# A change to a kernel

A Trainium2 kernel in raw Bass. Each change is traced through the code before it is run; then its result is given, and at the end why.

## The inputs

From the reference program:

~~~python
kernel_name = 'mk_xattn_ffn_d2_seqx_r8_7f0c51'
~~~

The reference program's inputs, by name, type and shape:

~~~text
x: float32 [32, 128, 128]
ctx_1024: float32 [32, 77, 128]
mask_1x1xSxS2_ik0: int32 [1, 1, 128, 77]
L0_xattn_wq: float32 [1024, 128]
L0_xattn_wk: float32 [256, 128]
L0_xattn_wv: float32 [256, 128]
L0_xattn_wo: float32 [128, 1024]
L0_xattn_q_norm_w: float32 [64]
L0_xattn_k_norm_w: float32 [64]
L0_ffn_wg: float32 [8, 128]
L0_ffn_w1: float32 [8, 256, 128]
L0_ffn_w3: float32 [8, 256, 128]
L0_ffn_w2: float32 [8, 128, 256]
L1_xattn_w_q: float32 [128, 128]
L1_xattn_w_k: float32 [128, 128]
L1_xattn_w_v: float32 [128, 128]
L1_xattn_w_o: float32 [128, 128]
L1_ffn_wqkv: float32 [2, 128, 1536]
L1_ffn_q_scale: float32 [2, 64]
L1_ffn_k_scale: float32 [2, 64]
L1_ffn_wo: float32 [2, 512, 128]
L1_ffn_ln_g: float32 [2, 128]
L1_ffn_ln_b: float32 [2, 128]
L1_ffn_w1: float32 [2, 128, 682]
L1_ffn_b1: float32 [2, 682]
L1_ffn_w2: float32 [2, 341, 128]
L1_ffn_b2: float32 [2, 128]
~~~

## The kernel

This version passes the check below. Parts that the changes do not touch are left out, as marked.

~~~python
from contextlib import ExitStack
import numpy as np
import concourse.bass as bass
from concourse import mybir
F32 = mybir.dt.float32
F32R = mybir.dt.float32r
BF16 = mybir.dt.bfloat16
I32 = mybir.dt.int32
ALU = mybir.AluOpType
ACT = mybir.ActivationFunctionType
AX = mybir.AxisListType
NB = 32
T = 128
D = 128
SK = 77
# ... lines 16 to 18 left out
H1, DH1 = 16, 8
# ... lines 20 to 34 left out
    def b(self, lag):
        if self.static and not 0 <= self.i - lag < self.n:
            return None
        return self.i - lag
    def m(self, lag, size):
        return (self.phase - lag) % size
    def seen(self, lag):
        return not self.static or self.i >= lag
    def upto(self, lag, base=0):
# ... lines 44 to 54 left out
def past(b):
    return type(b) is not int or b >= 0
def count(b, j=1, k=1, base=0):
    return (b + base) * k + j
def program(nc, out, x_in, ctx_in, mask_in, wq0_in, wkv0_in, wo0_in, nrm0_in, wg_in, w1e_in, w3e_in, w2e_in,
            l1_in, wqkv_in, qks_in, wol_in, lng_in, w1l_in, b1l_in, w2l_in,
            ident_in, band_in, rot_in, keyi_in, head_in):
    with ExitStack() as ctx:
        def sem(name):
            return ctx.enter_context(nc.semaphore(name))
        first = (nc.sbuf_base + 31) // 32 * 32
        room = [first]
        def at(name, shape, dt=F32):
            size = 2 if dt == BF16 else 4
            for n in shape[1:]:
                size *= n
            t = nc.alloc_sbuf_tensor_at(name, shape, dt, offset=room[0])
            room[0] += (size + 31) // 32 * 32
            assert room[0] <= nc.sbuf_usable_end, name
            return t
        R = [ctx.enter_context(nc.psum_tensor(f"slot{i}", [128, 2, 512], F32)) for i in range(4)]
        def bank(k):
            return R[k // 2][:, k % 2, :]
        X = at("X", [128, NB, D])
        mv = at("mv", [128, NB, 2])
        agg = at("agg", [128, ST, 2])
        eps = at("eps", [128, ST, 2])
        rs = at("rs", [128, NB])
        ident = at("ident", [128, 128])
        identb = at("identb", [128, 128], BF16)
        band = at("band", [128, 128])
# ... lines 86 to 92 stand in the diff
        nrm0 = at("nrm0", [128, 2])
        st = at("st", [128, ST, 6])
        stage = at("stage", [128, 2, 2048])
        wol = at("wol", [128, DEPTH, 4, 128])
        w2l = at("w2l", [128, DEPTH, 3, 128])
        lng = at("lng", [128, DEPTH, 2])
        b1l = at("b1l", [128, DEPTH, 6])
        rot = at("rot", [128, 2, 2, 64])
        qks = at("qks", [128, DEPTH, 2, 2, 64])
        T1 = at("T1", [128, DEPTH, 2, 64])
        T2 = at("T2", [128, DEPTH, 2, 64])
        attentions = room[0]
        wq0 = [at(f"wq0{p}", [128, H0 * DH0], F32R) for p in "hl"]
        wkv0 = [at(f"wkv0{p}", [128, 512], F32R) for p in "hl"]
        wo0 = at("wo0", [128, 8, 128])
        l1 = at("l1", [128, 4, 128])
        wgs = [at(f"wg{p}", [128, NE], F32R) for p in "hl"]
        wg = at("wg", [128, NE])
        experts = room[0]
        w1e = [at(f"w1e{p}", [128, 2048], F32R) for p in "hl"]
        w3e = [at(f"w3e{p}", [128, 2048], F32R) for p in "hl"]
        w2e = [at(f"w2e{p}", [128, NCH, 128], F32R) for p in "hl"]
# ... lines 115 to 147 left out
        a["sum"] = at("a_sum", [128, 16])
        a["rc"] = at("a_rc", [128, 16])
        a["pT"] = at("a_pT", [128, 16, 128])
# ... lines 151 to 153 left out
        g_["xn"] = at("b_xn", [128, GB, 128])
        g_["xT"] = [at(f"b_xT{p}", [128, 2, 512], F32R) for p in "hl"]
        g_["wt"] = at("b_wt", [128, 2, GB, NE])
        g_["wb"] = at("b_wb", [128, 2, 512])
        g_["s"] = at("b_s", [128, 2, 512])
        g_["sp"] = at("b_sp", [128, 2, 512])
        g_["g"] = at("b_g", [128, 4, 512])
        g_["gs"] = [at(f"b_g{p}", [128, 4, 512], F32R) for p in "hl"]
        g_["yT"] = at("b_yT", [128, 512])
        for n in ("m", "s", "rc", "m1", "k1", "m2", "k2", "dn", "rd"):
            g_["r" + n] = at("b_r" + n, [128, GB])
        for n in ("l", "e", "p", "q", "k", "o", "q2", "e2", "k2", "o2", "t"):
            g_["R" + n] = at("b_R" + n, [128, GB, NE])
        room[0] = ctx_end
        c_ = {}
        c_["xn"] = at("ac_xn", [128, 2, 128])
        c_["xT"] = at("c_xT", [128, 2, 128])
        c_["c"] = at("c_c", [128, 4, SK])
        c_["qT"] = [at(f"c_qT{p}", [128, 2, 128], F32R) for p in "hl"]
        c_["kh"] = at("c_kh", [128, SK], F32R)
        c_["kl"] = at("c_kl", [128, SK])
        c_["kb"] = [at(f"c_kb{p}", [128, 2, 4, SK], F32R) for p in "hl"]
# ... lines 176 to 181 stand in the diff
        room[0] = weights_end
        Z = at("Z", [128, NB, D])
        d = {}
        d["v1"] = at("d_v1", [128, 4, HL, 65])
        d["hT"] = [at(f"d_hT{p}", [128, 2, 128], F32R) for p in "hl"]
        d["z"] = at("d_zx", [128, 4, 128])
        both = room[0]
        d["sq"] = at("d_sq", [128, 1024])
        d["ss"] = at("d_ss", [128, 2, 16])
        d["vv"] = at("d_vv", [128, 2, 16])
        d["r"] = at("d_r", [128, 2, 16])
        d["A"] = at("d_A", [128, 2, 1024])
        d["B"] = at("d_B", [128, 2, 1024])
        d["qT"] = at("d_qT", [128, 8, 128])
        d["nm"] = at("d_nm", [128, 8])
        d["p"] = at("d_p", [128, 2, 8, 128])
        d["pT"] = at("d_pT", [128, 8, 128])
        d["rc"] = at("d_rc", [128, 8])
        d["on"] = at("d_on", [128, 2, 512])
        d["oT"] = at("d_oT", [128, 4, 128])
        room[0] = both
        f = {}
# ... lines 204 to 210 left out
        def S(name):
            if name not in made:
                made[name] = sem(name)
            return made[name]
        def load(e):
# ... lines 216 to 221 left out
            e.dma_start(X[:, 0:NB // 2, :], x_in[:, 0:half].rearrange("p (b d) -> p b d", d=D)).then_inc(S("x0_in"), 16)
            for dst, src in ((ident, ident_in), (band, band_in), (mask, mask_in), (nrm0, nrm0_in), (wg, wg_in)):
                laid(dst, src, "const_in")
            laid(ctx_sb, ctx_in, "ctx_in")
            e.dma_start(X[:, NB // 2:NB, :], x_in[:, half:2 * half].rearrange("p (b d) -> p b d", d=D)).then_inc(S("x1_in"), 16)
# ... lines 227 to 232 left out
        N_CONST, N_LATE = 5, 10
        def split_act(e):
            for n, (dst, w) in enumerate(((wq0[0][:], 1024), (wkv0[0][:], 512))):
                e.wait_ge(S(f"stage{n}_in"), 16)
                e.activation(dst, stage[:, n, 0:w], ACT.Copy).then_inc(S("high"), 1)
            e.wait_ge(S("const_in"), 16 * N_CONST)
            e.activation(wgs[0][:], wg[:], ACT.Copy).then_inc(S("high"), 1)
            e.activation(identb[:], ident[:], ACT.Copy).then_inc(S("high"), 1)
            for k in range(4):
                e.activation(bandb[:, k, :], band[:], ACT.Copy).then_inc(S("high"), 1)
        expert_weights = (w1e, w3e, w2e)
        def flat(w):
            return w[:] if len(w.shape) == 2 else w[:].rearrange("p a b -> p (a b)")
        def split_expert_act(e, n):
            e.wait_ge(S(f"stage{n % 2}_in"), 32 + 16 * (n // 2))
            e.activation(flat(expert_weights[n][0]), stage[:, n % 2, :], ACT.Copy).then_inc(S("high"), 1)
        def split_expert_dve(e, n):
            hi, lo = expert_weights[n]
            e.wait_ge(S("high"), 8 + n + 1)
            e.tensor_tensor(flat(lo), stage[:, n % 2, :], flat(hi).bitcast(F32), ALU.subtract).then_inc(S("split"), 1)
        def split_dve(e):
            e.memset(eps[:, :, 0:1], 0.0).then_inc(S("eps"), 1)
# ... lines 255 to 261 stand in the diff
                e.tensor_tensor(lo[:], stage[:, n, 0:w], hi[:].bitcast(F32), ALU.subtract).then_inc(S("split"), 1)
            e.wait_ge(S("high"), 3)
            e.tensor_tensor(wgs[1][:], wg[:], wgs[0][:].bitcast(F32), ALU.subtract).then_inc(S("split"), 1)
            e.tensor_scalar(maskb[:], mask[:].unsqueeze(1).to_broadcast([128, 4, SK]), 0.0, BAND, ALU.is_equal, ALU.mult)\
# ... lines 266 to 274 stand in the diff
            for u in range(ST):
                e.bn_stats(st[:, u, :], X[:, b + u, :]).then_inc(S("stat0"), 1)
            for u in range(ST):
                e.wait_ge(S("stat0"), b + u + 1)
                e.bn_aggr(agg[:, u, :], st[:, u, :]).then_inc(S("stat"), 1)
            e.wait_ge(S("stat"), b + ST)
            e.tensor_tensor(mv[:, b:b + ST, :], agg[:], eps[:], ALU.add).then_inc(S("var0"), 1)
        def first_roots(e, n):
            b = n * ST
            e.wait_ge(S("var0"), n + 1)
            e.tensor_tensor(rs[:, b:b + ST], mv[:, b:b + ST, 1:2].rearrange("p a b -> p (a b)"),
                            nhalf[:, 0:ST], ALU.pow).then_inc(S("rs"), 1)
        def start_pool(e):
            e.wait_ge(S("eps"), 3)
            first_roots(e, 0)
        def rows(ap, b):
            return ap[:, bass.ds(b, 1), :]
        def apart(e):
            e.sem_inc(S("apart"), 1)
        def passes(e, o, ws, xs):
            e.matmul(o, ws[1], xs[0], start=True, stop=False)
            e.matmul(o, ws[0], xs[1], start=False, stop=False)
# ... lines 297 to 303 stand in the diff
                    if it.seen(4):
                        e.wait_ge(S("ac_oTe"), it.upto(4))
                    if it.static:
                        if it.seen(2):
                            e.wait_ge(S("ac_v"), it.upto(2))
                    e.wait_ge(S("a_q"), count(b))
                    for c in range(8):
                        mm = e.transpose(R[1][:, c // 4, 128 * (c % 4):128 * (c % 4) + 128],
                                         a["q"][:, 128 * c:128 * c + 128], ident[:])
                    mm.then_inc(S("a_qT"), 1)
                b = it.b(1)
                if b is not None:
                    p = it.m(1, 2)
                    if it.seen(5):
                        e.wait_ge(S("ac_add"), it.upto(5))
                    if it.static:
                        if it.seen(2):
                            e.wait_ge(S("a_q"), it.upto(2))
                    if it.seen(1):
                        e.wait_ge(S("ac_xl"), it.upto(1))
                    if it.seen(2):
                        e.wait_ge(S("a_kTe"), it.upto(2))
                    e.wait_ge(S("ac_xl"), count(b))
# ... lines 327 to 331 left out
                if b is not None:
                    for half, slot in ((0, 2), (1, 3)):
# ... lines 334 to 336 left out
                        else:
                            if it.seen(3):
                                e.wait_ge(S("ac_expb"), it.upto(3))
                        e.wait_ge(S(("ac_na", "ac_nb")[half]), count(b))
                        for c in range(8):
                            h = 8 * half + 4 * (c // 4) + 2 * (c % 2) + c // 2 % 2
                            mm = e.transpose(R[slot][0:SK, c // 4, 128 * (c % 4):128 * (c % 4) + 128], a["p"][:, h, :], ident[:])
# ... lines 344 to 368 left out
                if b is not None:
# ... lines 370 to 378 left out
                    for g in range(HK0):
                        for odd in range(2):
                            mm = e.matmul(R[1][64 * odd:64 * odd + 64, g // 2, 256 * (g % 2):256 * (g % 2) + 256],
                                          a["v"][0:SK, it.m(3, 4), DH0 * g:DH0 * g + DH0],
                                          a["pT"][0:SK, 4 * g + 2 * odd:4 * g + 2 * odd + 2, :].rearrange("p a b -> p (a b)"),
                                          start=True, stop=True)
                    mm.then_inc(S("ac_PV"), 1)
# ... lines 386 to 389 left out
                if b is not None:
                    e.wait_ge(S("ac_xn"), count(b))
                    e.transpose(R[0][:, 1, 384:512], a["xn"][:, it.m(0, 2), :], ident[:]).then_inc(S("ac_xTp"), 1)
                b = it.b(1)
                if b is not None:
                    e.wait_ge(S("a_kn"), count(b))
                    for c in range(4):
                        mm = e.transpose(R[0][:, 1, SK * c:SK * c + SK],
                                         a["kn"][0:SK, c, :, :].rearrange("p a b -> p (a b)"), ident[0:SK, 0:SK])
# ... lines 399 to 413 left out
        def a_scalar(e):
            def body(it):
# ... lines 416 to 420 left out
                if b is not None:
                    e.wait_ge(S("a_projq"), count(b))
                    if past(b - 1):
# ... lines 424 to 426 left out
                if b is not None:
                    e.wait_ge(S("ac_PTa"), count(b))
                    e.activation(a["pT"][0:SK, 0:8, :].rearrange("p (a c) t -> p a (c t)", a=2), R[2][0:SK, :, :], ACT.Copy)\
                        .then_inc(S("ac_pTa"), 1)
                b = it.b(1)
                if b is not None:
                    e.wait_ge(S("a_kv"), count(b))
                    if past(b - 1):
# ... lines 435 to 437 left out
                    if past(b - 1):
# ... lines 439 to 445 left out
                if b is not None:
                    e.wait_ge(S("ac_PV"), count(b))
# ... lines 448 to 450 left out
                if b is not None:
                    e.wait_ge(S("a_nmb"), count(b))
                    exponentials(e, a, 3, 1, 4, SK, S("ac_expb"), a["rq"][:, it.m(2, 2), :])
# ... lines 454 to 462 left out
        def normalize(e, t, h, nk):
            p = t["p"][:, h, :]
            return e.tensor_tensor(p, p, t["rc"][:, h].unsqueeze(2).to_broadcast([128, h.stop - h.start, nk]), ALU.mult)
# ... lines 466 to 468 left out
        def a_vector(e):
            e.wait_ge(S("rs"), 1)
            def largest(b, it, half, slot):
# ... lines 472 to 474 left out
                e.tensor_reduce(a["mx"][:, h], s, AX.X, ALU.max, negate=True).then_inc(S(("ac_mxa", "ac_mxb")[half]), 1)
# ... lines 476 to 479 left out
            def sums(b, half):
                h = slice(8 * half, 8 * half + 8)
                e.wait_ge(S(("ac_expa", "ac_expb")[half]), count(b))
                e.tensor_reduce(a["sum"][:, h], a["p"][:, h, :], AX.X, ALU.add).then_inc(S(("ac_suma", "ac_sumb")[half]), 1)
                e.wait_ge(S(("ac_suma", "ac_sumb")[half]), count(b))
                e.reciprocal(a["rc"][:, h], a["sum"][:, h]).then_inc(S(("ac_rca", "ac_rcb")[half]), 1)
            def body(it):
                b = it.b(0)
                if b is not None:
                    layernorm(e, X, a["xn"], b, it.m(0, 2)).then_inc(S("ac_xn"), 1)
                b = it.b(3)
                if b is not None:
                    e.wait_ge(S("ac_PTb"), count(b))
                    e.tensor_copy(a["pT"][0:SK, 8:16, :].rearrange("p (a c) t -> p a (c t)", a=2), R[3][0:SK, :, :])\
# ... lines 494 to 498 left out
                if b is not None:
                    e.wait_ge(S("a_sqk"), count(b))
                    e.tensor_reduce(a["ssk"][0:SK, :], a["sqk"][0:SK, :].rearrange("p (h d) -> p h d", d=DH0),
                                    AX.X, ALU.add).then_inc(S("a_redk"), 1)
                    e.wait_ge(S("a_redk"), count(b))
                    e.tensor_scalar(a["vvk"][0:SK, :], a["ssk"][0:SK, :], 1.0 / DH0, RMS_EPS, ALU.mult, ALU.add)\
                        .then_inc(S("a_vvk"), 1)
                    e.wait_ge(S("a_sq"), count(b))
                    e.tensor_reduce(a["ssq"][:], a["sq"][:].rearrange("p (h d) -> p h d", d=DH0), AX.X, ALU.add)\
# ... lines 508 to 512 left out
                if b is not None:
                    e.wait_ge(S("a_redq"), count(b))
                    if past(b - 1):
                        e.wait_ge(S("a_rq"), count(b - 1))
                    e.tensor_scalar(a["vvq"][:], a["ssq"][:], 1.0 / DH0, RMS_EPS, ALU.mult, ALU.add)\
# ... lines 518 to 539 left out
                if b4 is not None:
                    e.wait_ge(S("ac_wo"), count(b4))
                    e.tensor_tensor(rows(X, b4), rows(X, b4), R[0][:, 0:1, 0:128], ALU.add).then_inc(S("ac_add"), 1)
# ... lines 543 to 547 left out
                if b4 is not None:
                    e.wait_ge(S("ac_add"), count(b4))
                    apart(e)
                    e.bn_stats(st[:, 0, :], rows(X, b4)).then_inc(S("ac_bn"), 1)
# ... lines 552 to 560 left out
        def stats_tail(e, b, bn, ag, vs, k=1, j=0, base=0):
            e.wait_ge(bn, count(b, j + 1, k, base))
            apart(e)
            e.bn_aggr(agg[:, 0, :], st[:, 0, :]).then_inc(ag, 1)
            e.wait_ge(ag, count(b, j + 1, k, base))
            e.tensor_tensor(rows(mv, b), agg[:, 0:1, :], eps[:, 0:1, :], ALU.add).then_inc(vs, 1)
        def root(e, b):
            apart(e)
            return e.tensor_tensor(rs[:, bass.ds(b, 1)], mv[:, bass.ds(b, 1), 1:2].rearrange("p a b -> p (a b)"),
                                   nhalf[:, 0:1], ALU.pow)
        def a_pool(e):
            e.wait_ge(S("ctx_in"), 16)
            def body(it):
# ... lines 574 to 577 left out
                if b is not None:
                    e.wait_ge(S("a_kr"), count(b))
                    if past(b - 1):
# ... lines 581 to 585 left out
                    if past(b - 1):
                        e.wait_ge(S("a_kT"), count(b - 1))
                    e.tensor_tensor(a["kn"][0:SK, :, :, :],
                                    a["kr"][0:SK, :].rearrange("p (h d) -> p h d", d=DH0).unsqueeze(2).to_broadcast([SK, 4, 2, DH0]),
                                    a["rk"][0:SK, :].unsqueeze(2).unsqueeze(3).to_broadcast([SK, 4, 2, DH0]),
# ... lines 591 to 596 left out
                if b is not None:
                    e.wait_ge(S("a_vvq"), count(b))
                    if past(b - 2):
                        e.wait_ge(S("ac_expb"), count(b - 2))
# ... lines 601 to 608 left out
        def split_context(e, t, it, b):
            m = it.m(0, 4)
            if past(it.i - 4):
# ... lines 612 to 614 left out
            apart(e)
            e.tensor_tensor(t["c"][1][:, m:m + 1, :], rows(ctx_sb, b), t["c"][0][:, m:m + 1, :].bitcast(F32),
                            ALU.subtract).then_inc(S("ac_cl"), 1)
        def b_tensor(e):
# ... lines 619 to 621 left out
            e.wait_ge(S("ac_expb"), count(NB - 1))
            e.wait_ge(S("split"), 6)
            t = g_
            def body(it):
                for c in range(NCH):
                    b = it.b(1)
                    if b is not None:
                        q = it.m(1, 2)
                        if c % 2 == 0:
                            if past(b - 1 if c == 0 else b):
                                e.wait_ge(S("b_wb"), count(b - 1 if c == 0 else b, NE if c == 0 else c // 2, NE))
                            e.wait_ge(S("b_wt"), count(b))
                            for j in range(GB):
                                mm = e.transpose(bank(1)[:, 128 * j:128 * j + 128],
                                                 t["wt"][:, q, j, c // 2:c // 2 + 1].to_broadcast([128, 128]), ident[:])
# ... lines 637 to 640 left out
                        if c < 2:
                            if past(b - 1):
                                e.wait_ge(S("b_sil"), count(b - 1, NCH - 1 + c, NCH))
                            if past(b - 1):
# ... lines 645 to 654 left out
                    if b is not None:
                        lag = 1 if c >= 3 else 2
                        if cy == 0:
                            if past(b - 2):
# ... lines 659 to 667 left out
                    if b is not None and c == 2:
                        if past(min(it.i - 3, NG - 1) if it.static else it.i - 3):
                            e.wait_ge(S("b_add"), count(min(it.i - 3, NG - 1) if it.static else it.i - 3))
                        if past(b - 1):
                            e.wait_ge(S("b_lm"), count(b - 1))
                        e.wait_ge(S("b_xn"), count(b, 2, 2))
                        for j in range(GB):
                            mm = e.transpose(bank(0)[:, 128 * j:128 * j + 128], t["xn"][:, j, :], ident[:])
# ... lines 676 to 683 left out
                    if b is not None and c == 12:
                        if it.b(0) is not None:
                            e.wait_ge(S("b_lm"), it.i + 1)
                        elif it.static:
                            if past(b - 1):
# ... lines 689 to 691 left out
                        for j in range(GB):
                            mm = e.transpose(bank(0)[:, 128 * j:128 * j + 128], t["yT"][:, 128 * j:128 * j + 128], ident[:])
                        mm.then_inc(S("b_yt"), 1)
            pipeline(e, NG, 4, 2, body)
        def b_scalar(e):
            t = g_
            e.wait_ge(S("ac_add"), count(NB - 1))
            def body(it):
                for c in range(NCH + 0):
                    b = it.b(1)
                    if b is not None:
                        if c % 2 == 0:
# ... lines 704 to 707 left out
                            else:
                                if past(b - 1):
# ... lines 710 to 714 left out
                        else:
                            if past(b - 1):
# ... lines 717 to 723 left out
                    if b is not None and c == 4:
                        e.wait_ge(S("b_y"), count(b))
                        if past(b - 1):
# ... lines 727 to 736 left out
        def b_vector(e):
            t = g_
            e.wait_ge(S("ac_rs"), count(NB - 1))
            bc = lambda x: t[x][:].unsqueeze(2).to_broadcast([128, GB, NE])
# ... lines 741 to 743 left out
            def router(it, b, n):
                if n == 0:
                    e.wait_ge(S("b_lg"), count(b))
                    e.tensor_reduce(t["rm"][:], lg, AX.X, ALU.max, negate=True).then_inc(S("b_m0"), 1)
                if n == 1:
                    e.wait_ge(S("b_m0"), count(b))
                    e.tensor_tensor(t["Rl"][:], lg, bc("rm"), ALU.add).then_inc(S("b_lm"), 1)
                if n == 2:
                    e.wait_ge(S("b_ex"), count(b))
                    e.tensor_reduce(t["rs"][:], t["Re"][:], AX.X, ALU.add).then_inc(S("b_ro"), 1)
                if n == 3:
                    e.wait_ge(S("b_ro"), count(b, 1, NR - 3))
                    e.reciprocal(t["rrc"][:], t["rs"][:]).then_inc(S("b_ro"), 1)
# ... lines 757 to 759 left out
                if n == 5:
                    e.wait_ge(S("b_ro"), count(b, 3, NR - 3))
                    e.tensor_reduce(t["rm1"][:], t["Rp"][:], AX.X, ALU.max).then_inc(S("b_ro"), 1)
# ... lines 763 to 768 left out
                if n == 8:
                    e.wait_ge(S("b_ro"), count(b, 6, NR - 3))
                    e.tensor_reduce(t["rk1"][:], t["Rk"][:], AX.X, ALU.max).then_inc(S("b_ro"), 1)
# ... lines 772 to 774 left out
                if n == 10:
                    e.wait_ge(S("b_ro"), count(b, 8, NR - 3))
                    e.scalar_tensor_tensor(out=t["Rq2"][:], in0=t["Ro"][:], scalar=-2.0, in1=t["Rp"][:],
                                       op0=ALU.mult, op1=ALU.add).then_inc(S("b_ro"), 1)
                if n == 11:
                    e.wait_ge(S("b_ro"), count(b, 9, NR - 3))
                    e.tensor_reduce(t["rm2"][:], t["Rq2"][:], AX.X, ALU.max).then_inc(S("b_ro"), 1)
# ... lines 782 to 787 left out
                if n == 14:
                    e.wait_ge(S("b_ro"), count(b, 12, NR - 3))
                    e.tensor_reduce(t["rk2"][:], t["Rk2"][:], AX.X, ALU.max).then_inc(S("b_ro"), 1)
# ... lines 791 to 793 left out
                if n == 16:
                    e.wait_ge(S("b_ro"), count(b, 14, NR - 3))
                    e.tensor_tensor(t["Rt"][:], t["Ro"][:], t["Ro2"][:], ALU.add).then_inc(S("b_ro"), 1)
# ... lines 797 to 799 left out
                if n == 18:
                    e.wait_ge(S("b_ro"), count(b, 16, NR - 3))
                    e.tensor_tensor(t["rdn"][:], t["rm1"][:], t["rm2"][:], ALU.add).then_inc(S("b_ro"), 1)
                if n == 19:
                    e.wait_ge(S("b_ro"), count(b, 17, NR - 3))
                    e.reciprocal(t["rrd"][:], t["rdn"][:]).then_inc(S("b_ro"), 1)
# ... lines 806 to 808 left out
            def body(it):
                for c in range(NCH):
                    b = it.b(0)
                    if b is not None and c < 2:
                        for j in (2 * c, 2 * c + 1):
                            i = e.tensor_scalar(t["xn"][:, j:j + 1, :], rows(X, b * GB + j),
# ... lines 815 to 822 left out
                    if b is not None:
# ... lines 824 to 827 left out
                        else:
                            if past(b - 1):
# ... lines 830 to 842 left out
                    if b is not None and c == 13:
                        e.wait_ge(S("b_yt"), count(b))
                        e.tensor_tensor(X[:, bass.ds(b * GB, GB), :], X[:, bass.ds(b * GB, GB), :],
                                        bank(0).rearrange("p (a b) -> p a b", b=128), ALU.add).then_inc(S("b_add"), 1)
                    if b is not None and c == 14:
                        e.wait_ge(S("b_add"), count(b))
                        apart(e)
                        for j in range(GB):
                            e.bn_stats(st[:, j, :], rows(X, b * GB + j)).then_inc(S("b_bn"), 1)
                    if b is not None and c == 15:
                        e.wait_ge(S("b_bn"), count(b, GB, GB))
                        apart(e)
# ... lines 855 to 857 left out
                        e.tensor_tensor(mv[:, bass.ds(b * GB, GB), :], agg[:, 0:GB, :], eps[:, 0:GB, :], ALU.add).then_inc(S("b_ve"), 1)
            pipeline(e, NG, 4, 2, body)
        def b_pool(e):
            t = g_
            e.wait_ge(S("ac_add"), count(NB - 1))
            def body(it):
                b = it.b(1)
                if b is not None:
                    for c in range(NCH):
# ... lines 867 to 871 left out
                        else:
                            if past(b - 1):
                                e.wait_ge(S("b_g"), count(b - 1, NCH + c - 1, NCH))
                        e.tensor_tensor(t["sp"][:, c % 2, :], t["s"][:, c % 2, :], t["wb"][:, c // 2 % 2, :], ALU.mult)\
                            .then_inc(S("b_sp"), 1)
                b = it.b(2)
                if b is not None:
                    e.wait_ge(S("b_ve"), count(b))
                    apart(e)
                    e.tensor_tensor(rs[:, bass.ds(b * GB, GB)], mv[:, bass.ds(b * GB, GB), 1:2].rearrange("p a b -> p (a b)"),
                                    nhalf[:, 0:GB], ALU.pow)\
                        .then_inc(S("b_rs"), 1)
            pipeline(e, NG, 4, 2, body)
        d_weights = ((0, slice(0, 1536), wqkv[0], 64), (1, slice(0, 1536), wqkv[1], 48),
                     (0, slice(0, 2 * HID), w1l[0], 80), (0, slice(2 * HID, 4 * HID), w1l[1], 80))
        def split_layers_act(e, n):
            half, cols, (hi, _), value = d_weights[n]
            e.wait_ge(S(f"stage{half}_in"), value)
            e.activation(hi[:], stage[:, half, cols], ACT.Copy).then_inc(S("high"), 1)
        def split_layers_dve(e, n):
            half, cols, (hi, lo), _ = d_weights[n]
            e.wait_ge(S("high"), 11 + n + 1)
            e.tensor_tensor(lo[:], stage[:, half, cols], hi[:].bitcast(F32), ALU.subtract).then_inc(S("split"), 1)
# ... lines 895 to 901 stand in the diff
                    if b is not None:
                        if half == 0:
                            if it.seen(4):
                                e.wait_ge(S("ac_pTb"), it.upto(4, NB))
                        else:
                            if it.seen(3):
                                e.wait_ge(S("ac_pTa"), it.upto(3, NB))
                        e.wait_ge(S(("ac_expa", "ac_expb")[half]), count(b, base=NB))
                        for k in range(8):
                            mm = e.transpose(R[1][0:SK, k // 4, 128 * (k % 4):128 * (k % 4) + 128],
                                             t["p"][:, it.m(3, 2), 8 * half + k, :], ident[:])
                        mm.then_inc(S(("ac_PTa", "ac_PTb")[half]), 1)
                    b = it.b(2)
                    if b is not None:
                        e.wait_ge(S("c_ql"), count(b))
                        e.wait_ge(S("c_kb"), count(b))
                        if half == 0:
                            if it.seen(3):
                                e.wait_ge(S("ac_expa"), it.upto(3, NB))
                        else:
                            if it.seen(3):
                                e.wait_ge(S("ac_expb"), it.upto(3, NB))
# ... lines 924 to 933 left out
                b = it.b(1)
                if b is not None:
                    if it.seen(2):
                        e.wait_ge(S("c_kb"), it.upto(2))
                    e.wait_ge(S("ac_xh"), count(b, base=NB))
                    e.wait_ge(S("ac_ch"), count(b, base=NB))
                    c = t["c"][:, it.m(1, 4), :]
                    e.matmul(R[0][0:SK, 0, 256:384], c, l1[:, 2, :], start=True, stop=True)
                    e.matmul(R[0][:, 0, 0:128], l1[:, 0, :], t["xT"][:, it.m(1, 2), :], start=True, stop=True)
                    e.matmul(R[0][:, 0, 128:128 + SK], l1[:, 1, :], c, start=True, stop=True).then_inc(S("c_proj"), 1)
                if it.b(3) is not None or it.b(0) is not None or it.b(4) is not None:
                    if it.seen(4):
                        e.wait_ge(S("ac_oTe"), it.upto(4, NB))
                    if it.seen(1):
                        e.wait_ge(S("ac_xh"), it.upto(1, NB))
                    if it.seen(5):
                        e.wait_ge(S("ac_add"), it.upto(5, NB))
                b = it.b(3)
                if b is not None:
                    e.wait_ge(S("ac_pTb"), count(b, base=NB))
                    for j in range(4):
                        for g in range(4):
# ... lines 956 to 967 stand in the diff
                    e.transpose(R[0][:, 1, 128:256], t["xn"][:, it.m(0, 2), :], ident[:]).then_inc(S("ac_xTp"), 1)
                b = it.b(4)
                if b is not None:
                    e.wait_ge(S("ac_oTe"), count(b, base=NB))
                    e.matmul(R[0][:, 1, 256:384], t["oT"][:, it.m(4, 2), :], l1[:, 3, :], start=True, stop=True)\
                        .then_inc(S("ac_wo"), 1)
            pipeline(e, NB, 4, 4, body)
# ... lines 975 to 981 stand in the diff
                    for half in range(2):
                        e.wait_ge(S(("ac_PTa", "ac_PTb")[half]), count(b, base=NB))
                        e.activation(t["pT"][0:SK, 8 * half:8 * half + 8, :].rearrange("p (a c) t -> p a (c t)", a=2),
                                     R[1][0:SK, :, :], ACT.Copy).then_inc(S(("ac_pTa", "ac_pTb")[half]), 1)
                b = it.b(2)
                if b is not None:
                    p = {"p": t["p"][:, it.m(2, 2), :, :], "nm": t["nm"]}
                    e.wait_ge(S("ac_mxa"), count(b, base=NB))
                    exponentials(e, p, 2, 0, 4, SK, S("ac_expa"))
                b = it.b(1)
                if b is not None:
                    e.wait_ge(S("c_proj"), count(b))
                    e.activation(t["qT"][0][:, it.m(1, 2), :], R[0][:, 0, 0:128], ACT.Copy, scale=float(DH1) ** -0.5)
                    e.activation(t["kh"][:], R[0][:, 0, 128:128 + SK], ACT.Copy)
                    vz = t["vz"][0:SK, it.m(1, 4), :, :].rearrange("p g (j k) -> p g j k", k=32 + DH1)[:, :, :, 0:DH1]
                    e.activation(vz, R[0][0:SK, 0, 256:384].rearrange("p (g j k) -> p g j k", g=4, k=DH1), ACT.Copy)\
                        .then_inc(S("ac_v"), 1)
                b = it.b(2)
                if b is not None:
                    e.wait_ge(S("ac_mxb"), count(b, base=NB))
                    exponentials(e, p, 3, 1, 4, SK, S("ac_expb"))
                if it.static and 0 <= it.i <= 3:
                    split_layers_act(e, it.i)
            pipeline(e, NB, 4, 4, body)
        def c_vector(e):
            t = c_
            e.wait_ge(S("b_rs"), count(NG - 1))
            e.memset(t["vz"][:], 0.0).then_inc(S("c_const"), 1)
            def largest(b, half, slot):
                s = R[slot][:, :, 0:4 * SK].rearrange("p a (j k) -> p a j k", k=SK)
                e.wait_ge(S(("ac_Sa", "ac_Sb")[half]), count(b, base=NB))
                e.tensor_reduce(t["nm"][:, 8 * half:8 * half + 8], s, AX.X, ALU.max, negate=True)\
                    .then_inc(S(("ac_mxa", "ac_mxb")[half]), 1)
            def body(it):
                b = it.b(0)
                if b is not None:
                    layernorm(e, X, t["xn"], b, it.m(0, 2)).then_inc(S("ac_xn"), 1)
                b = it.b(2)
# ... lines 1020 to 1025 stand in the diff
                    e.scalar_tensor_tensor(out=t["qT"][1][:, it.m(1, 2), :], in0=R[0][:, 0, 0:128], scalar=float(DH1) ** -0.5,
                                           in1=t["qT"][0][:, it.m(1, 2), :].bitcast(F32), op0=ALU.mult, op1=ALU.subtract)\
                        .then_inc(S("c_ql"), 1)
                    e.tensor_tensor(t["kl"][:], R[0][:, 0, 128:128 + SK], t["kh"][:].bitcast(F32), ALU.subtract)\
                        .then_inc(S("c_kl"), 1)
                    blocks = head[:].unsqueeze(2).to_broadcast([128, 4, SK])
                    e.tensor_tensor(t["kb"][0][:, it.m(1, 2), :, :], t["kh"][:].bitcast(F32).unsqueeze(1).to_broadcast([128, 4, SK]),
                                    blocks, ALU.mult)
                    e.wait_ge(S("c_kl"), count(b))
                    e.tensor_tensor(t["kb"][1][:, it.m(1, 2), :, :], t["kl"][:].unsqueeze(1).to_broadcast([128, 4, SK]),
                                    blocks, ALU.mult).then_inc(S("c_kb"), 1)
                b3, b4, b0 = it.b(3), it.b(4), it.b(0)
                if b4 is not None:
                    e.wait_ge(S("ac_wo"), count(b4, base=NB))
                elif b0 is not None:
                    e.wait_ge(S("ac_xTp"), count(b0, base=NB))
                elif b3 is not None:
# ... lines 1043 to 1049 stand in the diff
                    e.wait_ge(S("ac_xTp"), count(b0, base=NB))
                    e.tensor_copy(t["xT"][:, it.m(0, 2), :], R[0][:, 1, 128:256]).then_inc(S("ac_xh"), 1)
                if b4 is not None:
                    e.tensor_tensor(rows(X, b4), rows(X, b4), R[0][:, 1:2, 256:384], ALU.add).then_inc(S("ac_add"), 1)
                if b4 is not None:
                    e.wait_ge(S("ac_add"), count(b4, base=NB))
                    apart(e)
                    e.bn_stats(st[:, 0, :], rows(X, b4)).then_inc(S("ac_bn"), 1)
                    stats_tail(e, b4, S("ac_bn"), S("ac_ag"), S("ac_ve"), base=NB)
                if it.static and 0 <= it.i <= 3:
                    split_layers_dve(e, it.i)
                if it.static and it.i in (1, 2):
                    l = it.i - 1
                    e.tensor_tensor(T1[:, l, :, :], rot[:, 0, :, :], qks[:, l, 0, :, :], ALU.mult).then_inc(S("d_con"), 1)
                    e.tensor_tensor(T2[:, l, :, :], rot[:, 1, :, :], qks[:, l, 1, :, :], ALU.mult).then_inc(S("d_con"), 1)
            pipeline(e, NB, 4, 4, body)
        def c_pool(e):
            e.wait_ge(S("b_add"), count(NG - 1))
            def body(it):
                b = it.b(0)
                if b is not None:
                    m = it.m(0, 4)
                    if past(it.i - 4):
# ... lines 1073 to 1078 stand in the diff
                    root(e, b).then_inc(S("ac_rs"), 1)
            pipeline(e, NB, 4, 4, body)
        def load_d(e):
            e.wait_ge(S("b_add"), count(NG - 1))
            e.dma_start(stage[:, 0, 0:1536], wqkv_in[:, 0:1536]).then_inc(S("stage0_in"), 16)
            e.dma_start(stage[:, 1, 0:1536], wqkv_in[:, 1536:3072]).then_inc(S("stage1_in"), 16)
            e.wait_ge(S("split"), 7)
            e.dma_start(stage[:, 0, 0:4 * HID], w1l_in).then_inc(S("stage0_in"), 16)
        def d_start(e):
            e.memset(H2[0:1, :, 64:128], 0.0).then_inc(S("d_con"), 1)
            e.memset(d["v1"][:], 1.0).then_inc(S("d_con"), 1)
            e.memset(d["z"][0:1, :, 64:128], 0.0).then_inc(S("d_con"), 1)
            e.wait_ge(S("d_con"), 7)
        def da_start(e, l):
            if l == 0:
                e.wait_ge(S("ac_add"), count(NB - 1, base=NB))
                e.wait_ge(S("ac_rs"), count(NB - 1, base=NB))
            else:
                e.wait_ge(S("f_add"), count(NG - 1))
                e.wait_ge(S("f_lo"), count(NG - 1))
        def da_tensor(e, l):
            t, B = d, NB * l
            da_start(e, l)
            e.wait_ge(S("split"), 10)
            e.wait_ge(S("d_con"), 7)
            def body(it):
                b = it.b(2)
                if b is not None:
                    x = [x[:, it.m(2, 2), :] for x in t["hT"]]
                    if past(b - 1):
                        e.wait_ge(S("d_B"), count(b - 1, base=B))
                    if past(b - 1):
# ... lines 1111 to 1123 left out
                if b is not None:
# ... lines 1125 to 1127 left out
                    for c in range(8):
                        mm = e.transpose(R[2][:, c // 4, 128 * (c % 4):128 * (c % 4) + 128],
                                         t["A"][:, it.m(3, 2), 128 * c:128 * c + 128], ident[:])
                    mm.then_inc(S("d_qkTp"), 1)
                b = it.b(4)
                if b is not None:
# ... lines 1134 to 1136 left out
                    for c in range(8):
                        mm = e.transpose(R[3][:, c // 4, 128 * (c % 4):128 * (c % 4) + 128], t["p"][:, it.m(4, 2), c, :], ident[:])
                    mm.then_inc(S("d_PT"), 1)
                b = it.b(5)
                if b is not None:
# ... lines 1142 to 1144 left out
                    for c in range(4):
                        mm = e.transpose(R[1][:, 1, 128 * c:128 * c + 128], t["on"][:, it.m(5, 2), 128 * c:128 * c + 128], ident[:])
# ... lines 1147 to 1166 left out
                if b is not None:
                    e.wait_ge(S(f"d_z_{it.m(1, 4)}"), 8 * (b + B) + 32 - 8 * it.m(1, 4))
                    e.transpose(R[1][:, 0, 128:256], t["z"][:, it.m(1, 4), :], ident[:]).then_inc(S("d_zT"), 1)
# ... lines 1170 to 1176 left out
                if b is not None:
                    e.wait_ge(S("d_pT"), count(b, base=B))
                    for h in range(HL):
                        mm = e.matmul(R[3][:, h // 4, 65 * (h % 4):65 * (h % 4) + 65], t["pT"][:, 4 * (h % 2) + h // 2, :],
# ... lines 1181 to 1183 left out
        def da_scalar(e, l):
            t, B = d, NB * l
            da_start(e, l)
            def body(it):
                b = it.b(2)
                if b is not None:
                    e.wait_ge(S("d_qkp"), count(b, base=B))
                    if past(b - 1):
# ... lines 1192 to 1203 left out
                if b is not None:
                    e.wait_ge(S("d_PT"), count(b, base=B))
                    e.activation(t["pT"][:].rearrange("p (a c) t -> p a (c t)", a=2), R[3][:], ACT.Copy).then_inc(S("d_pT"), 1)
# ... lines 1207 to 1223 left out
        def da_vector(e, l):
            t, B = d, NB * l
            da_start(e, l)
            def body(it):
                b = it.b(5)
                if b is not None:
                    o = R[3][:, :, 0:260].rearrange("p a (j k) -> p a j k", k=65)
                    rc = t["rc"][:].rearrange("p (a j) -> p a j", a=2)
                    e.wait_ge(S("d_PV"), count(b, base=B))
                    e.reciprocal(rc, o[:, :, :, 64]).then_inc(S("d_rc"), 1)
                    e.wait_ge(S("d_rc"), count(b, base=B))
                    e.tensor_tensor(t["on"][:, it.m(5, 2), :].rearrange("p (a j k) -> p a j k", a=2, j=4), o[:, :, :, 0:64],
                                    rc.unsqueeze(3).to_broadcast([128, 2, 4, 64]), ALU.mult).then_inc(S("d_on"), 1)
                b = it.b(0)
                if b is not None and l == 0:
                    e.tensor_scalar(rows(Z, b), rows(X, b), mv[:, bass.ds(b, 1), 0:1].rearrange("p a b -> p (a b)"),
                                    rs[:, bass.ds(b, 1)], ALU.subtract, ALU.mult).then_inc(S("d_zn"), 1)
                b = it.b(2)
                if b is not None:
# ... lines 1243 to 1248 left out
                    e.tensor_reduce(t["ss"][:, p, :], t["sq"][:].rearrange("p (h d) -> p h d", d=DL), AX.X, ALU.add)\
                        .then_inc(S("d_red"), 1)
                    e.wait_ge(S("d_red"), count(b, base=B))
                    if past(it.i - 4):
                        e.wait_ge(S("d_r"), count(it.i - 4, base=B))
                    e.tensor_scalar(t["vv"][:, p, :], t["ss"][:, p, :], 1e-24, None, ALU.max).then_inc(S("d_vv"), 1)
                    e.tensor_tensor(A, qk, T1[:, l, :, :].unsqueeze(2).to_broadcast([128, 2, HL, DL]), ALU.mult)
                    for h in range(2):
                        i = e.tensor_tensor(Bt[:, :, :, 32 * h:32 * h + 32], qk[:, :, :, 32 - 32 * h:64 - 32 * h],
                                            T2[:, l, :, 32 * h:32 * h + 32].unsqueeze(2).to_broadcast([128, 2, HL, 32]),
# ... lines 1259 to 1261 left out
                if b is not None:
# ... lines 1263 to 1265 left out
                    e.tensor_reduce(R[0][:, 0, 0:8], R[2][:].rearrange("p a (j k) -> p a j k", k=128), AX.X, ALU.max, negate=True)\
# ... lines 1267 to 1271 left out
                if b6 is not None:
                    m = it.m(6, 4)
                    e.wait_ge(S(f"d_h2_{m}"), 8 * (b6 + B) + 32 - 8 * m)
                    apart(e)
# ... lines 1276 to 1283 left out
                if b5 is not None:
                    e.wait_ge(S("d_wo"), count(b5, base=B))
                    e.tensor_tensor(rows(Z, b5), rows(Z, b5), R[1][:, 0:1, 0:128], ALU.add).then_inc(S("d_add"), 1)
# ... lines 1287 to 1289 left out
        def da_pool(e, l):
            t, B = d, NB * l
            da_start(e, l)
            def body(it):
                b = it.b(2)
                if b is not None:
                    p = it.m(2, 2)
                    e.wait_ge(S("d_vv"), count(b, base=B))
                    if past(it.i - 4):
# ... lines 1299 to 1301 left out
                    e.tensor_tensor(t["A"][:, p, :], t["A"][:, p, :], t["B"][:, p, :], ALU.add).then_inc(S("d_rt"), 1)
                    e.wait_ge(S("d_rt"), count(b, base=B))
                    A = t["A"][:, p, 512:1024].rearrange("p (h d) -> p h d", d=DL)
                    e.tensor_tensor(A, A, t["r"][:, p, 8:16].unsqueeze(2).to_broadcast([128, HL, DL]), ALU.mult)\
# ... lines 1306 to 1311 left out
        def da_sync(e, l):
# ... lines 1313 to 1317 left out
            def body(it):
                b = it.b(0)
                if b is not None:
                    m = it.m(0, 4)
                    if l == 0:
                        e.wait_ge(S("d_zn"), count(b))
                        apart(e)
                    if it.seen(4):
                        e.wait_ge(S("d_zT"), it.upto(4, B))
                        apart(e)
# ... lines 1328 to 1339 left out
        def df_tensor(e, l):
# ... lines 1341 to 1344 left out
            def body(it):
                for c, n in enumerate(HC):
                    b = it.b(1)
                    if b is not None:
                        x = [x[:, it.m(1, 2), :] for x in t["hs"]]
                        e.wait_ge(S("f_lo"), count(b, base=B))
                        if past(b - 1):
# ... lines 1352 to 1357 left out
                    if b is not None and c == 0:
                        if past(b - 1):
# ... lines 1360 to 1369 left out
                    if b is not None and c == 0:
                        if past(b - 1):
                            e.wait_ge(S("f_hn"), count(b - 1, base=B))
                        e.wait_ge(S("f_xn"), count(b, base=B))
                        for j in range(GB):
                            mm = e.transpose(R[0][:, 0, 128 * j:128 * j + 128], t["xn"][:, j, :], ident[:])
                        mm.then_inc(S("f_xT"), 1)
            pipeline(e, NG, 4, 2, body)
        def df_scalar(e, l):
            t, B = f, NG * l
            df_start(e, l)
            def body(it):
                for c, n in enumerate(HC):
                    b = it.b(1)
                    if b is not None:
                        e.wait_ge(S("f_g"), count(b, c + 1, 3, base=B))
                        if past(b - 1):
# ... lines 1387 to 1394 left out
        def df_vector(e, l):
# ... lines 1396 to 1399 left out
            def body(it):
                for c, n in enumerate(HC):
                    b = it.b(1)
                    if b is not None:
                        e.wait_ge(S("f_a"), count(b, c + 1, 3, base=B))
                        e.wait_ge(S("f_gl"), count(b, c + 1, 3, base=B))
                        e.scalar_tensor_tensor(out=t["gt"][0:n, it.m(1, 2), c, :], in0=R[1 + c][0:n, 0, :],
                                               scalar=b1l[0:n, l, c:c + 1], in1=t["gl"][0:n, c, :], op0=ALU.add, op1=ALU.mult)\
# ... lines 1408 to 1417 left out
                    if b is not None and c == 0:
                        zr = Z[:, bass.ds(b * GB, GB), :]
                        e.wait_ge(S("f_y"), count(b, base=B))
                        e.tensor_tensor(zr, zr, R[0][:, 1, :].rearrange("p (a b) -> p a b", b=128), ALU.add).then_inc(S("f_add"), 1)
                        if l == DEPTH - 1:
# ... lines 1423 to 1426 left out
                            e.tensor_tensor(t["o"][:, m, :].rearrange("p (a b) -> p a b", b=128), zr, X[:, bass.ds(b * GB, GB), :],
                                            ALU.add).then_inc(S("f_o"), 1)
                    b = it.b(0)
                    if b is not None and c == 0:
                        m = it.m(0, 2)
                        e.wait_ge(S("f_xT"), count(b, base=B))
                        e.tensor_scalar(t["hn"][:, m, :], R[0][:, 0, :], lng[:, l, 0:1], lng[:, l, 1:2], ALU.mult, ALU.add)\
# ... lines 1434 to 1526 left out
def constants():
    c = {}
    c["ident"] = np.eye(128, dtype=np.float32)
# ... lines 1530 to 1533 left out
    base = (half + 0.4 * DL) / (1.4 * DL)
# ... lines 1535 to 1541 left out
    c["head"] = (np.arange(128)[:, None] // DH1 % 4 == np.arange(4)[None]).astype(np.float32)
# ... lines 1543 to 1557 left out
~~~

## The check

Each version is built for the chip and then run in the instruction-level simulator with its race detector on. The run must end, and the outputs must be finite and agree with the reference within bounds. A version can fail by a data race, a semaphore race, a deadlock, NaN or inf, wrong values, a read of memory that it has not written, or a refusal by the build. The simulator fills memory that was never written with NaN and refuses most reads of bytes that still belong to an earlier tile.

## Change 1, to the kernel above

~~~diff
--- before.py
+++ after.py
@@ -86,7 +86,6 @@
         bandb = at("bandb", [128, 4, 128], BF16)
         mask = at("mask", [128, SK], I32)
         maskb = at("maskb", [128, 4, SK], BF16)
-        onesz = at("onesz", [128, 4, 4, DH1])
         nhalf = at("nhalf", [128, 32])
         head = at("head", [128, 4])
         keyi = at("keyi", [128, GB, NE])
@@ -176,6 +175,9 @@
         c_["vz"] = at("c_vz", [128, 4, 4, 4 * 40])
         c_["nm"] = at("c_nm", [128, 16])
         c_["p"] = at("c_p", [128, 2, 16, SK])
+        c_["sum"] = at("c_sum", [128, 16])
+        c_["rc"] = at("c_rc", [128, 16])
+        c_["rx"] = at("c_rx", [128, 16, DH1])
         c_["rcT"] = at("c_rcT", [128, 128])
         c_["pT"] = at("c_pT", [128, 16, 128])
         c_["oT"] = at("c_oT", [128, 2, 128])
@@ -255,7 +257,6 @@
             e.memset(eps[:, :, 1:2], LN_EPS).then_inc(S("eps"), 1)
             e.memset(nhalf[:], -0.5).then_inc(S("eps"), 1)
             e.wait_ge(S("eps"), 3)
-            e.memset(onesz[:], 0.0).then_inc(S("const"), 1)
             e.memset(a["kb"][:], 0.0).then_inc(S("const"), 1)
             for n, ((hi, lo), w) in enumerate(((wq0, 1024), (wkv0, 512))):
                 e.wait_ge(S("high"), n + 1)
@@ -266,9 +267,7 @@
                 .then_inc(S("const"), 1)
             e.tensor_tensor(a["wqk"][:], nrm0[:, 0:1], nrm0[:, 1:2], ALU.mult).then_inc(S("const"), 1)
             first_stats(e, 0)
-            e.wait_ge(S("const"), 4)
-            for j in range(4):
-                e.memset(onesz[:, j, j, :], 1.0).then_inc(S("c_const"), 1)
+            e.wait_ge(S("const"), 3)
         def first_stats(e, n):
             b = n * ST
             e.wait_ge(S(f"x{2 * b // NB}_in"), 16)
@@ -297,7 +296,7 @@
             return e.matmul(o, ws[0], xs[0], start=False, stop=True)
         def a_tensor(e):
             e.wait_ge(S("split"), 3)
-            e.wait_ge(S("const"), 4)
+            e.wait_ge(S("const"), 3)
             def body(it):
                 b = it.b(2)
                 if b is not None:
@@ -895,7 +894,7 @@
         def c_tensor(e):
             t = c_
             e.wait_ge(S("b_add"), count(NG - 1))
-            e.wait_ge(S("c_const"), 5)
+            e.wait_ge(S("c_const"), 1)
             def body(it):
                 for half, slot in ((0, 2), (1, 3)):
                     b = it.b(3)
@@ -956,12 +955,9 @@
                             mm = e.matmul(R[0][32 * g:32 * g + 32, 1, 0:128],
                                           t["vz"][0:SK, it.m(3, 4), g, 32 * j:32 * j + 32], t["pT"][0:SK, 4 * g + j, :],
                                           start=(j == 0), stop=(j == 3))
-                    for j in range(4):
-                        for g in range(4):
-                            mm = e.matmul(R[0][32 * g:32 * g + 32, 1, 384:512],
-                                          onesz[0:SK, j, :, :].rearrange("p a b -> p (a b)"), t["pT"][0:SK, 4 * g + j, :],
-                                          start=(j == 0), stop=(j == 3))
-                    mm.then_inc(S("ac_PV"), 1)
+                    e.wait_ge(S("c_rx"), count(b))
+                    e.transpose(R[0][:, 1, 384:512], t["rx"][:].rearrange("p a b -> p (a b)"), ident[:])\
+                        .then_inc(S("ac_PV"), 1)
                 b = it.b(0)
                 if b is not None:
                     e.wait_ge(S("ac_xn"), count(b, base=NB))
@@ -975,7 +971,7 @@
         def c_scalar(e):
             t = c_
             e.wait_ge(S("b_add"), count(NG - 1))
-            e.wait_ge(S("c_const"), 5)
+            e.wait_ge(S("c_const"), 1)
             def body(it):
                 b = it.b(3)
                 if b is not None:
@@ -1020,6 +1016,14 @@
                 if b is not None:
                     largest(b, 0, 2)
                     largest(b, 1, 3)
+                b = it.b(3)
+                if b is not None:
+                    e.wait_ge(S("ac_expb"), count(b, base=NB))
+                    e.tensor_reduce(t["sum"][:], t["p"][:, it.m(3, 2), :, :], AX.X, ALU.add).then_inc(S("c_sum"), 1)
+                    e.wait_ge(S("c_sum"), count(b))
+                    if past(b - 1):
+                        e.wait_ge(S("c_rx"), count(b - 1))
+                    e.reciprocal(t["rc"][:], t["sum"][:]).then_inc(S("c_rc"), 1)
                 b = it.b(1)
                 if b is not None:
                     e.wait_ge(S("ac_v"), count(b, base=NB))
@@ -1043,7 +1047,7 @@
                     e.wait_ge(S("ac_PV"), count(b3, base=NB))
                 if b3 is not None:
                     e.wait_ge(S("ac_PV"), count(b3, base=NB))
-                    e.reciprocal(t["rcT"][:], R[0][:, 1, 384:512]).then_inc(S("c_rcT"), 1)
+                    e.tensor_copy(t["rcT"][:], R[0][:, 1, 384:512]).then_inc(S("c_rcT"), 1)
                     e.wait_ge(S("c_rcT"), count(b3))
                     e.tensor_tensor(t["oT"][:, it.m(3, 2), :], R[0][:, 1, 0:128], t["rcT"][:], ALU.mult).then_inc(S("ac_oTe"), 1)
                 if b0 is not None:
@@ -1073,6 +1077,13 @@
                         e.wait_ge(S("c_proj"), count(it.i - 4))
                     apart(e)
                     e.tensor_copy(c_["c"][:, m:m + 1, :], rows(ctx_sb, b)).then_inc(S("ac_ch"), 1)
+                b = it.b(3)
+                if b is not None:
+                    e.wait_ge(S("c_rc"), count(b))
+                    if past(b - 1):
+                        e.wait_ge(S("ac_PV"), count(b - 1, base=NB))
+                    apart(e)
+                    e.tensor_copy(c_["rx"][:], c_["rc"][:].unsqueeze(2).to_broadcast([128, 16, DH1])).then_inc(S("c_rx"), 1)
                 b = it.b(4)
                 if b is not None:
                     e.wait_ge(S("ac_ve"), count(b, base=NB))
~~~

### Trace

1. The hunks in order.
   - `onesz` ([128,4,4,8] F32, 512 B) goes from the fixed area.
   - `c_sum` (64 B), `c_rc` (64 B) and `c_rx` (512 B) join the c buffers after `c_p`.
   - The zero memset of `onesz`, with its `const` increment, goes.
   - The four 1.0 memsets, with their `c_const` increments, go; the wait on `const` becomes 3.
   - `a_tensor` waits `const` 3; `c_tensor` and `c_scalar` wait `c_const` 1.
   - In `c_tensor`, sixteen ones matmuls into `R[0][:, 1, 384:512]` become a wait on `c_rx` and one transpose of `rx`.
   - `c_vector` gains a sum and a reciprocal at lag 3; its PSUM reciprocal becomes a copy.
   - `c_pool` gains a broadcast copy `rc` to `rx` at lag 3.

2. Constants. The printed increments of `const` are the `kb` memset, `maskb` and `wqk`: 3 after the change. `c_const` now comes only from `e.memset(t["vz"][:], 0.0)`: 1. Both new waits match exactly. Any use of `const` in the unprinted lines cannot be judged. The only printed reader of `onesz` is gone.

3. Space. The c buffers begin 512 B lower and gain 640 B, so their end rises by 128 B. Their printed sizes come to about 41 KB, while the b buffers exceed 45 KB from their large entries alone and now sit lower. The growth is small and the total cannot be formed. Three more semaphores are made by `S`; the printed names come to fewer than the 256 on the core, of which some are reserved.

4. Head order and values. Old: the matmul for (j, g) used `onesz[j]`, with ones in row block j, so partition 32g+8j+d held the sum of head 4g+j. New: `rx` flattened has column 8h+d. After transposing, partition 8h+d with h = 4g+j is 32g+8j+d. Is the head index of `p` the one in `pT`? `t["p"][:, ..., 8 * half + k, :]` goes to bank k//4, column block k%4, and the copy puts it at `pT` index 8·half+k. The orders agree. The sum runs over all 77 columns of `p`, just as the matmul ran over partitions 0:SK. The negated maximum serves as the bias, so each sum should be nonzero. Copying the transposed reciprocal gives the `rcT` that was formerly a reciprocal of sums, and the multiply is unchanged.

5. Slot of `p`. Scalar writes `it.m(2, 2)` in trip i−1 for block i−3; vector reads `it.m(3, 2)` in trip i. Both are (phase at i − 3) mod 2. Trip 3: block 0, `ac_expb` wait count(0, base=32) = 33. Trip 10: block 7, wait 40. Trip 34: block 31, wait 64. All match.

6. Does waiting on `ac_expb` alone cover heads 0 to 7, whose increment is `ac_expa`? Scalar issues the expa group of block b before the expb group, in the same body. The Trainium skill's page on PSUM states that the ScalarE queue is strict FIFO. The semaphore fires when the later group's instruction completes, so the earlier writes of that engine precede it. Within this kernel `ac_v` likewise sits only on the third of three activations, with vector reading `kh` and `qT` behind it. The suspicion closes on that engine's ordering.

7. Reuse of `p`. Block b+2 overwrites the slot of block b. Scalar waits `ac_mxa` for b+2 first, and vector emits that in trip b+4, after its `c_sum` wait for b in trip b+3. The reduce of b has therefore completed before the overwrite.

8. `sum`, `rc`, `rx`. The reciprocal waits on `c_sum` at count(b), which covers the same-engine read that VectorE's own per-op DRAIN does not protect. Pool waits `c_rc` at count(b) before reading. The next write of `rc` waits `c_rx` at count(b−1). The next write of `rx` waits `ac_PV` at count(b−1, base=32), carried by the transpose that reads it. Does the next write of `sum` race with the previous reciprocal? Late in the preceding trip vector waits `ac_PV` for b−1, which follows `c_rx`, which follows `c_rc` for b−1, so that reciprocal is complete. For b = 0 `past(-1)` skips both back waits, and no earlier user exists within c.

9. Earlier tenants of the bytes. The b-phase buffers may share these addresses. Vector starts after `b_rs` at NG and pool after `b_add` at NG, and the first new writes follow a chain through c scores and exponentials that begin after `b_add`. On the other end, every new access precedes `ac_PV` of block 31, hence `ac_oTe`, `ac_wo` and `ac_add`, on which `da_start` waits.

10. Deadlock, middle trip i = 10. Vector reaches the sum of block 7 after `largest(8)`, which needs tensor's scores of 8 in trip 10; those precede tensor's `c_rx` wait. `ac_expb` of 7 came from scalar trip 9. Vector then needs `c_rx` of 6, which pool made in trip 9 before waiting for `ac_ve` of 5. Pool trip 10 takes `c_rc` of 7 and `ac_PV` of 6 (tensor trip 9), makes `c_rx` of 7, and only afterwards waits `ac_ve` of 6. Tensor passes and emits `ac_PV` of 7, the `xTp` transpose of block 10, then `ac_wo` of 6. Vector's late part follows. At trip 3 no back waits exist. At trip 34 blocks 31 and 30 still meet the same order. No cycle appears.

11. PSUM. The transpose writes slot 0, bank 1, columns 384:512, over all four quadrants. The four accumulation groups in columns 0:128 have all ended with `stop=(j == 3)`, so cleared `has_written` bits discard no partial sum; the skill says only bits, not data, are cleared. Vector's accesses to that bank are fenced by the kept waits on `ac_oTe`, `ac_xh` and `ac_add` before PV, and vector waits for `ac_wo`, `ac_xTp` or `ac_PV` before reading. The added pause for `c_rx` brings in no other reader of the bank.

12. Operand legality. The pool copy reads and writes SBUF only, with a step-0 broadcast source. The transpose takes a contiguous [128,128] F32 SBUF input with F32 `ident`. `tensor_copy` from PSUM on vector is permitted, and the following multiply has one PSUM input and one SBUF input. Each name is written before its first read, over all 128 partitions.

13. Weighing. No certain fault was met. The riskiest new access is the reduce over both halves of `p` behind one semaphore; `e.wait_ge(S("ac_expb"), count(b, base=NB))` closes it through scalar's strict order, and the `ac_mxa` chain closes its reuse. Only unprinted waits on `const` leave doubt. The forecast is a pass.

Verdict before the run: it passes the check (chance of passing: 88 in 100).

### Result

The version passed the check. It also gave the right result on a Trainium2 chip.

## Why change 1 passed

A near version deadlocked:

~~~text
DeadlockException: Deadlock detected!
simulate(): machine quiescent with 9 timeline(s) still parked — deadlock:
  Core 0: PE waits for PL, PL waits for DVE, DVE waits for PE.
  The program has branches, so an instruction said to be still to come may never run.
  Core 0: PE is stuck at I-11011 (Matmult, kernel.py:959): c_rx (Sem235) is 1 and must be >= 2. PL I-7826 (TensorCopy, kernel.py:1090) would add 1, but comes 6 instructions after I-7805, where PL is stuck; 6 more instructions would add to it.
[cut]
~~~

From that version to this one:

~~~diff
--- before.py
+++ after.py
@@ -1078,8 +1078,4 @@
                     apart(e)
                     e.tensor_copy(c_["c"][:, m:m + 1, :], rows(ctx_sb, b)).then_inc(S("ac_ch"), 1)
-                b = it.b(4)
-                if b is not None:
-                    e.wait_ge(S("ac_ve"), count(b, base=NB))
-                    root(e, b).then_inc(S("ac_rs"), 1)
                 b = it.b(3)
                 if b is not None:
@@ -1089,4 +1085,8 @@
                     apart(e)
                     e.tensor_copy(c_["rx"][:], c_["rc"][:].unsqueeze(2).to_broadcast([128, 16, DH1])).then_inc(S("c_rx"), 1)
+                b = it.b(4)
+                if b is not None:
+                    e.wait_ge(S("ac_ve"), count(b, base=NB))
+                    root(e, b).then_inc(S("ac_rs"), 1)
             pipeline(e, NB, 4, 4, body)
         def load_d(e):
~~~

The easiest place to break was Pool's order within a trip of `c_pool`. In trip i, tensor waits `e.wait_ge(S("c_rx"), count(b))` for block i−3 before it issues the `wo` matmul that increments `ac_wo` for block i−4. Vector needs that `ac_wo` for its `ac_add`, and only then reaches `stats_tail`, which increments `ac_ve` for block i−4. Pool must therefore make `c_rx` for i−3 before `e.wait_ge(S("ac_ve"), count(b, base=NB))` for i−4. This version puts the `it.b(3)` block first.

The near version had the `it.b(4)` block first. Trip 3 has no block 4 back, so `c_rx` reached 1. In trip 4 Pool waits for `ac_ve` of block 0 (33), while tensor waits for `c_rx` of block 1: "c_rx (Sem235) is 1 and must be >= 2". The copy at I-7826 sits behind I-7805, where Pool is stuck; I-7805 is likely at the `ac_ve` wait, which the message does not name. "PE waits for PL, PL waits for DVE, DVE waits for PE" is that cycle. The rule comes from the code, confirmed by the message: each engine's stream is in order, so no engine may wait for a result that depends on its own later instruction. The near version was not run on a chip.

The trace in hindsight. The forecast was right. Step 10 decided it: it has Pool make `c_rx` of 7 and "only afterwards" wait for `ac_ve` of 6, the order whose reversal deadlocked. Step 13 put the reduce of `p` ahead of this order as the main risk. Recounted: `const` 3, `c_const` 1, waits 33, 40 and 64, net 128 B. Step 4's use of the maximum as bias rests on the unprinted `exponentials`. Step 3's semaphore margin is loose: the message numbers `c_rx` Sem235, though an id is not a count. The passing result settles the space and semaphore doubts, the unprinted `const` waits, and, for the simulator, the single `ac_expb` wait. The chip result was also right.

To carry over. When a producer step is added to an engine that already waits for an older block in the same trip, trace whether that older wait depends, through the other engines, on the new step. If it does, the new step must be issued first.
